# A change to a kernel

A Trainium2 kernel in raw Bass. Each change is traced through the code before it is run; then its result is given, and at the end why.

## The inputs

From the reference program:

~~~python
kernel_name = 'mk_xattn_ffn_d1_seqx_r8_d9cb2f'
~~~

The reference program's inputs, by name, type and shape:

~~~text
x: float32 [16, 128, 256]
ctx_2048: float32 [16, 128, 256]
mask_BxS2_ff1: float32 [16, 128]
L0_xattn_Wq: float32 [256, 256]
L0_xattn_bq: float32 [256]
L0_xattn_Wk: float32 [256, 256]
L0_xattn_bk: float32 [256]
L0_xattn_Wv: float32 [256, 256]
L0_xattn_bv: float32 [256]
L0_xattn_Wqf: float32 [64, 16]
L0_xattn_Wkf: float32 [64, 16]
L0_xattn_Wo: float32 [256, 256]
L0_xattn_bo: float32 [256]
L0_ffn_gate_w: float32 [256, 8]
L0_ffn_w1: float32 [8, 256, 896]
L0_ffn_w2: float32 [8, 896, 256]
L0_ffn_w3: float32 [8, 256, 896]
~~~

## The kernel

This version passes the check below. Parts that the changes do not touch are left out, as marked.

~~~python
from contextlib import ExitStack
import concourse.bass as bass
from concourse import mybir
P = 128
T, D = 2048, 256
NT = T // P
NPR = NT // 2
KD = D // P
NH, HD, FD = 16, 16, 64
HALF = NH * FD // KD
QUART = HALF // 2
PAIRS = NH // 2
AUG = HD + 1
E, M = 8, 896
MB = M // P
MC = M // 2
ROW = D + 2
CAP = T + P
PAD_AT = E * CAP
CUT = (0, 2, 6, 12, NT)
EARLY = ((0, 0, 5), (1, 0, 5), (1, P, 5), (0, P, 6))
AHEAD = len(EARLY)
LIMITS = {5: (P, 2 * P), 6: (2 * P, 2 * P)}
SURE = 2 * T // P
MOST = SURE + E + AHEAD
TILES = MOST + 2
W13, W2 = KD * M, MB * D
WALL = 2 * W13 + W2
PIECE = 896
PIECES = WALL // PIECE
# ... lines 31 to 39 left out
def build(nc, x, ctxT, maskT, wqT, bq, wkT, bk, wvT, bv, bdq, bdk, woT, bo, gate, w1, w2, w3, out):
    bucket = nc.dram_tensor("bucket", [PAD_AT + P, ROW], F32, kind="Internal").ap()
    with ExitStack() as stack:
        def sb(name, shape, dt=F32):
            return stack.enter_context(nc.sbuf_tensor(name, shape, dt))
        def sem(name):
            return stack.enter_context(nc.semaphore(name))
# ... lines 47 to 53 stand in the diff
        ones = sb("ones", [P, P], BF16)
        before = sb("before", [P, P], BF16)
        expert_no = sb("expert_no", [P, E])
# ... lines 57 to 59 left out
        next_free, short = sb("next_free", [P, E]), sb("short", [P, E])
        minus_half = sb("minus_half", [P, NT])
        pad_rows = sb("pad_rows", [P, ROW])
# ... lines 63 to 93 stand in the diff
        silu_first = sb("silu_first", [P, 1])
        prob = sb("prob", [P, 2, E])
        best, best_i, best_f = sb("best", [P, 2, 8]), sb("best_i", [P, 2, 8], U32), sb("best_f", [P, 2, 2])
# ... lines 97 to 105 left out
        tab_count = sb("tab_count", [1, E], I32)
# ... lines 107 to 113 left out
        tab_row, tab_expert, tab_first, tab_active = (
# ... lines 115 to 117 left out
        g_hi = halves[:, 0:M].rearrange("p (k n) -> p k n", n=P)
        g_lo = halves[:, M:2 * M].rearrange("p (k n) -> p k n", n=P)
        y = qf[:, 4:8, :]
        x_in = x_all[:, 0:4 * ROW].rearrange("p (u d) -> p u d", u=4)
# ... lines 122 to 128 left out
        wk_halves, wv_halves, wo_halves, bdk_halves, bdq_halves = (
            sem(n) for n in ("wk_halves", "wv_halves", "wo_halves", "bdk_halves", "bdq_halves"))
        c_hi_ready, c_lo_ready = sem("c_hi_ready"), sem("c_lo_ready")
        raw_loaded, hi_ready, expert_ready = sem("raw_loaded"), sem("hi_ready"), sem("expert_ready")
# ... lines 133 to 145 left out
        x2T_done, x2T_ready, logits_done = sem("x2T_done"), sem("x2T_ready"), sem("logits_done")
# ... lines 147 to 152 left out
        pad_stored, pads_first = [sem(f"pad_stored{i}") for i in range(3)], sem("pads_first")
        gate_pass = sem("gate_pass")
        x_in_loaded = [sem(f"x_in_loaded{i}") for i in range(4)]
        xT_done, x_hi_ready, x_lo_ready = sem("xT_done"), sem("x_hi_ready"), sem("x_lo_ready")
        h_done, silu_ready, g_ready = sem("h_done"), sem("silu_ready"), sem("g_ready")
        gT_done, g_hi_ready, g_lo_ready = sem("gT_done"), sem("g_hi_ready"), sem("g_lo_ready")
        y_done, y_ready, y_added = sem("y_done"), sem("y_ready"), sem("y_added")
        def settle(eng):
            eng.sem_inc(gate_pass, 1)
        def tiles_of_mixture(eng, step):
            for t in range(AHEAD, 8):
# ... lines 164 to 167 left out
            with eng.Fori(SURE // 4, MOST // 4) as r:
                def tile_if_used(i):
                    go = eng.value_load(tab_active[0:1, bass.ds(4 * r + i, 1)], min_val=0, max_val=1)
# ... lines 171 to 175 left out
        def last_tile(eng, drain):
            n = tiles_used(eng)
            for v in range(4):
                with eng.If(eng.value_load(tab_last[0:1, v:v + 1], min_val=0, max_val=1)):
# ... lines 180 to 183 left out
        def tiles_used(eng):
            return eng.value_load(tab_used[0:1, 0:1], min_val=0, max_val=MOST - SURE) + SURE
        def early(t):
            return isinstance(t, int) and t < AHEAD
        def rows_bank(t):
            return bank[4 if isinstance(t, int) and t < 2 else 7]
        def g_banks(t):
            return ((bank[4], 0, 4), (bank[6 if early(t) else 5], 4, MB))
        def out_bank(i):
            return bank[7 if i == NPR - 1 else 2]
        def weight_rows(e):
            return (
                (0, W13, w1[e].rearrange("(k p) m -> p k m", p=P), M),
                (W13, W13, w3[e].rearrange("(k p) m -> p k m", p=P), M),
                (2 * W13, W2, w2[e].rearrange("(k p) m -> p k m", p=P), D),
# ... lines 199 to 209 left out
        def _(sp):
            def load_x(i):
                a, b = CUT[i], CUT[i + 1]
# ... lines 213 to 220 stand in the diff
            def load_early(t):
                e, row, pairs = EARLY[t]
                for odd in range(2):
                    sp.wait_ge(scattered[odd], 64 * ((pairs + 1 - odd) // 2))
                sp.dma_start(x_in[:, t, :], bucket[e * CAP + row:e * CAP + row + P, :]).then_inc(x_in_loaded[t], 16)
            sp.dma_start(c_in[:], context(0)).then_inc(c_loaded, 16)
# ... lines 227 to 230 left out
            sp.dma_start(wq_s[:], wqT.rearrange("(k p) n -> p k n", p=P)).then_inc(wq_loaded, 16)
# ... lines 232 to 234 left out
            sp.dma_start(c_in[:], context(1)).then_inc(c_loaded, 16)
            sp.dma_start(wo_s, woT.rearrange("(k p) n -> p k n", p=P)).then_inc(wo_loaded, 16)
            sp.dma_start(bo_s[:], bo.to_broadcast([P, D])).then_inc(out_w_loaded, 16)
# ... lines 238 to 241 left out
            for e, row, _ in EARLY:
                sp.dma_start(bucket[e * CAP + row:e * CAP + row + P, :], pad_rows[:]).then_inc(pads_first, 16)
            sp.dma_start(out[T:T + P, :], pad_rows[:, 0:D]).then_inc(x2_stored[0], 16)
            sp.dma_start(bucket[PAD_AT:PAD_AT + P, :], pad_rows[:]).then_inc(pad_stored[1], 16)
# ... lines 246 to 249 left out
            sp.wait_ge(wo_halves, 2)
            load_expert(0)
            for i in range(NPR):
                if i >= 2:
                    store_x2(i - 2)
                if i == 5:
                    sp.wait_ge(expert_ready, 1)
                    load_expert(1)
                if i + 2 < NPR:
                    sp.wait_ge(c_lo_ready, i + 2)
                    sp.dma_start(c_in[:], context(i + 2)).then_inc(c_loaded, 16)
# ... lines 261 to 263 left out
            sp.wait_ge(expert_ready, 2)
            load_expert(2)
# ... lines 266 to 289 stand in the diff
            def inverse_root(r, var, half, step_sem, done):
                pool.tensor_scalar(r[0], var, EPS, None, ALU.add).then_inc(step_sem, 1)
                pool.wait_ge(step_sem, done + 1)
                pool.tensor_tensor(r[1], r[0], half, ALU.pow).then_inc(step_sem, 1)
                pool.wait_ge(step_sem, done + 2)
                pool.tensor_tensor(r[2], r[1], r[1], ALU.mult).then_inc(step_sem, 1)
                pool.wait_ge(step_sem, done + 3)
                pool.tensor_tensor(r[3], r[2], r[0], ALU.mult).then_inc(step_sem, 1)
                pool.wait_ge(step_sem, done + 4)
                pool.tensor_scalar(r[2], r[3], -0.5, 1.5, ALU.mult, ALU.add).then_inc(step_sem, 1)
                pool.wait_ge(step_sem, done + 5)
                pool.tensor_tensor(r[4], r[1], r[2], ALU.mult).then_inc(step_sem, 1)
            def inverse_roots_x(c):
                a, b = CUT[c], CUT[c + 1]
                pool.wait_ge(mv_ready, b)
                inverse_root([rs1[:, i, a:b] for i in range(5)], mv[:, a:b, 1], minus_half[:, a:b], rs1_step, 6 * c)
# ... lines 306 to 308 left out
            def low_context(i):
                pool.wait_ge(c_hi_ready, i + 1)
                pool.tensor_tensor(c_lo[:], c_in[:], c_hi[:].bitcast(F32), ALU.subtract).then_inc(c_lo_ready, 1)
            def add_out_bias(i):
# ... lines 313 to 316 left out
                pool.tensor_tensor(both, both, bo_s[:].rearrange("p (n d) -> p n d", n=1).to_broadcast([P, 2, D]),
# ... lines 318 to 323 left out
            def scatter(i):
                if i == 0:
                    pool.wait_ge(pads_first, 16 * AHEAD)
# ... lines 327 to 330 left out
                for o in range(2):
                    for k in range(2):
                        pool.indirect_dma_start(out=bucket, out_offset=bass.IndirectOffsetOnAxis(ap=slot[:, o, k:k + 1], axis=0),
                                                in_=rows[i % 2][:, o, k, :], in_offset=None).then_inc(scattered[i % 2], 16)
            def low_piece(e, j):
                pool.wait_ge(hi_ready, PIECES * e + j + 1)
                at = (e % 2) * WALL + j * PIECE
                last = pool.tensor_tensor(w_lo[:, at:at + PIECE], raw[:, j * PIECE:(j + 1) * PIECE],
                                          w_hi[:, at:at + PIECE].bitcast(F32), ALU.subtract)
                if j == PIECES - 1:
                    last.then_inc(expert_ready, 1)
            pool.memset(pad_rows[:], 0.0).then_inc(zeroed, 1)
# ... lines 343 to 350 left out
            pool.memset(v_aug[:], 1.0)
            pool.memset(kv[:], 0.0)
            pool.iota(pad_rows[:, D:D + 1].bitcast(U32), pattern=[[0, 1]], base=T, channel_multiplier=1).then_inc(consts_ready, 1)
            low_context(0)
            inverse_roots_x(0)
# ... lines 356 to 358 left out
            pool.iota(expert_base[:], pattern=[[CAP, E]], base=0, channel_multiplier=0, allow_small_or_imprecise_dtypes=True)
            pool.iota(steps[:], pattern=[[0, E], [P, NT]], base=0, channel_multiplier=0, allow_small_or_imprecise_dtypes=True)
            for i in LIMITS:
                pool.memset(limit[i][:, 2:E], 0.0)
                for e in range(2):
                    pool.memset(limit[i][:, e:e + 1], float(e * CAP + LIMITS[i][e]))
            pool.memset(cap_step[:, 0:1], float(CAP))
            pool.memset(cap_step[:, 1:2], float(CAP - 2 * P))
            pool.memset(cap_step[:, 2:E], float(CAP))
            pool.iota(tile_no[:], pattern=[[1, TILES]], base=-AHEAD, channel_multiplier=0,
                      allow_small_or_imprecise_dtypes=True).then_inc(consts_ready, 1)
            inverse_roots_x(1)
            low_context(1)
            add_out_bias(0)
# ... lines 373 to 382 stand in the diff
                    token_numbers(i - 2)
                if i + 1 < NPR:
# ... lines 385 to 387 left out
                    low_piece(0, 2 * i - 4)
                    low_piece(0, 2 * i - 3)
# ... lines 390 to 397 stand in the diff
                if tile_live(t, -1):
                    pool.wait_ge(y_added, 16 * t)
                if not isinstance(t, int):
                    settle(pool)
                pool.indirect_dma_start(out=out, out_offset=bass.IndirectOffsetOnAxis(ap=x_in[:, v, D:D + 1].bitcast(U32), axis=0),
                                        in_=y[:, v, :], in_offset=None, compute_op=ALU.add).then_inc(y_added, 16)
            def mix(t, u):
                if not tile_live(t, -1):
                    return
                first = pool.value_load(tab_first[0:1, bass.ds(t, 1)], min_val=0, max_val=1)
                def low_halves(parts):
                    with pool.If(first):
                        e = pool.value_load(tab_expert[0:1, bass.ds(t, 1)], min_val=1, max_val=E - 2)
                        at = pool.snap(((e + 1) % 2) * WALL)
                        for i in parts:
                            pool.wait_ge(hi_ready, PIECES * e + (PIECES + 2 * i + 2))
                            last = low_part(at, i)
                        if i == 2:
                            last.then_inc(expert_ready, 1)
# ... lines 417 to 435 left out
            pool.wait_ge(y_added, 16 * n)
        @block.tensor
        def _(pe):
# ... lines 439 to 443 left out
            def project_keys(i):
                pe.wait_ge(c_lo_ready, i + 1)
                if i == 0:
                    pe.wait_ge(wk_halves, 2)
                else:
                    pe.wait_ge(xnT_ready, i + 1)
                for h in range(KD):
                    for k in range(KD):
                        last = halves_product(bank[4][:, h * 2 * P:(h + 1) * 2 * P],
                                              (wk_hi[:, k, h * P:(h + 1) * P], wk_lo[:, k, h * P:(h + 1) * P]),
                                              (c_hi[:, k, :], c_lo[:, k, :]), k == 0, k == KD - 1)
                last.then_inc(k_done, 1)
            def project_queries(i):
# ... lines 457 to 461 left out
                for h in range(KD):
                    for k in range(KD):
                        last = nc.tensor.matmul(bank[5][:, h * 2 * P:(h + 1) * 2 * P], wq_s[:, k, h * P:(h + 1) * P],
                                                xnT[:, k, :], start=(k == 0), stop=(k == KD - 1))
                last.then_inc(q_done, 1)
            def key_features(i):
# ... lines 468 to 474 left out
                for o in range(2):
                    for h in range(KD):
                        for part in range(3):
                            for g in range(2):
                                at = slice(64 * g, 64 * g + 64)
                                last = nc.tensor.matmul(bank[2 * o + g][:, h * 2 * P:(h + 1) * 2 * P],
                                                        (kT_lo if part == 1 else kT_hi)[at, h, o * P:(o + 1) * P],
                                                        (bdk_lo if part == 2 else bdk_hi)[at, :],
# ... lines 483 to 485 left out
            def query_features(i):
                pe.wait_ge(qT_lo_ready, i + 1)
                pe.wait_ge(kf_ready, 4 * (i + 1))
                if i == 0:
                    pe.wait_ge(bdq_halves, 2)
                for h in range(KD):
                    for part in range(3):
                        for r in range(4):
                            at = slice(32 * r, 32 * r + 32)
                            last = nc.tensor.matmul(bank[r][:, h * 2 * P:(h + 1) * 2 * P],
                                                    (bdq_lo if part == 2 else bdq_hi)[at, :],
                                                    (qT_lo if part == 1 else qT_hi)[at, h, :],
                                                    start=(part == 0), stop=(part == 2))
                            if h == KD - 1 and part == 2:
                                last.then_inc(qf_done, 1)
            def project_values(i):
                pe.wait_ge(kT_lo_ready, i + 1)
                if i == 0:
                    pe.wait_ge(wv_halves, 2)
                for o in range(2):
                    for k in range(KD):
                        last = halves_product(bank[4][:, o * D:(o + 1) * D],
                                              (c_hi[:, k, o * P:(o + 1) * P], c_lo[:, k, o * P:(o + 1) * P]),
                                              (wv_hi[:, k, :], wv_lo[:, k, :]), k == 0, k == KD - 1)
                last.then_inc(v_done, 1)
            def transpose_x(i):
                pe.wait_ge(xn_ready, i + 1)
                if i > 0:
                    pe.wait_ge(v_ready, i)
                b = bank[7] if i == 0 else bank[4]
                for o in range(2):
                    for k in range(KD):
                        at = k * 2 * P + o * P
                        last = nc.tensor.transpose(b[:, at:at + P], xn[:, o, k * P:(k + 1) * P], ident[:])
                last.then_inc(tr_done, 1)
            def transpose_x2(i):
# ... lines 522 to 526 left out
                for o in range(2):
                    for k in range(KD):
                        at = k * 2 * P + o * P
                        last = nc.tensor.transpose(bank[5][:, at:at + P], rows[i % 2][:, o, 0, k * P:(k + 1) * P], ident[:])
                last.then_inc(x2T_done, 1)
            def gather(i, o):
# ... lines 533 to 540 left out
                for j in range(PAIRS):
                    for half in range(2):
                        last = nc.tensor.matmul(bank[6 + o][half * FD:(half + 1) * FD, j * AUG:(j + 1) * AUG],
                                                kf[:, o, (2 * j + half) * FD:(2 * j + half + 1) * FD],
                                                v_m[:, o, 2 * j + half, :], start=True, stop=True)
                last.then_inc(kv_done, 1)
            def read(i, o):
                pe.wait_ge(kv_ready, 2 * i + o + 1)
                pe.wait_ge(qf_ready, 4 * (i + 1))
                for j in range(PAIRS):
                    last = nc.tensor.matmul(bank[6 + o][:, j * 2 * AUG:(j + 1) * 2 * AUG], qf[:, j, o * P:(o + 1) * P],
                                            kv[:, o, j, :], start=True, stop=True)
                if o == 1:
                    last.then_inc(qkv_done, 1)
            def logits(i):
# ... lines 556 to 558 left out
                for o in range(2):
                    for k in range(KD):
                        for half in range(2):
                            at = o * P + half * (P // 2)
                            last = nc.tensor.matmul(bank[5][half * (P // 2):(half + 1) * (P // 2), o * E:(o + 1) * E],
                                                    x2T[:, k, at:at + P // 2], gate_s[:, k, :],
                                                    start=(k == 0), stop=(k == KD - 1))
                last.then_inc(logits_done, 1)
            def transpose_attention(i):
                pe.wait_ge(att_ready, i + 1)
                for o in range(2):
                    for k in range(KD):
                        at = k * 2 * P + o * P
                        last = nc.tensor.transpose(bank[7][:, at:at + P],
                                                   att[:, o].rearrange("p h d -> p (h d)")[:, k * P:(k + 1) * P], ident[:])
                last.then_inc(attT_done, 1)
            def project_attention(i):
                pe.wait_ge(attT_lo_ready, i + 1)
                if i == 0:
                    pe.wait_ge(wo_halves, 2)
                if i + 1 < NPR:
                    pe.wait_ge(qf_ready, 4 * (i + 1) + 1)
                for o in range(2):
                    for k in range(KD):
                        last = halves_product(out_bank(i)[:, o * D:(o + 1) * D],
                                              (attT_hi[:, k, o * P:(o + 1) * P], attT_lo[:, k, o * P:(o + 1) * P]),
                                              (wo_hi[:, k, :], wo_lo[:, k, :]), k == 0, k == KD - 1)
                last.then_inc(proj_done, 1)
            def rank(i):
                pe.wait_ge(chosen_ready, i + 1)
                pe.wait_ge(exp_ready, i + 1)
                if i >= 1:
                    pe.wait_ge(counted_step, 2 * i)
                so_far = counted[i % 2]
                nc.tensor.matmul(bank[5][:, 0:E], before[:], chosen[:, 0, :], start=True, stop=False)
                nc.tensor.matmul(bank[5][:, 0:E], ones[:], so_far[:], start=False, stop=True)
                nc.tensor.matmul(bank[5][:, E:2 * E], before[:], chosen[:, 1, :], start=True, stop=False)
                nc.tensor.matmul(bank[5][:, E:2 * E], ones[:], chosen[:, 0, :], start=False, stop=False)
                last = nc.tensor.matmul(bank[5][:, E:2 * E], ones[:], so_far[:], start=False, stop=True)
                if i in LIMITS:
                    last = nc.tensor.matmul(bank[5][:, 2 * E:3 * E], ones[:], so_far[:], start=True, stop=True)
                if i == NPR - 1:
                    nc.tensor.matmul(bank[5][:, 2 * E:3 * E], ones[:], so_far[:], start=True, stop=False)
                    nc.tensor.matmul(bank[5][:, 2 * E:3 * E], ones[:], chosen[:, 0, :], start=False, stop=False)
                    last = nc.tensor.matmul(bank[5][:, 2 * E:3 * E], ones[:], chosen[:, 1, :], start=False, stop=True)
                last.then_inc(rank_done, 1)
            pe.wait_ge(consts_ready, 1)
# ... lines 606 to 620 stand in the diff
                    transpose_x(i + 1)
                key_features(i)
                read(i - 1, 1)
                if i >= 2:
                    transpose_x2(i - 2)
                query_features(i)
                if i >= 2:
                    logits(i - 2)
                transpose_attention(i - 1)
                if i + 1 < NPR:
                    project_keys(i + 1)
# ... lines 632 to 639 stand in the diff
                    pe.wait_ge(v_ready, NPR)
                if isinstance(t, int) and t == 2:
                    pe.wait_ge(x2_ready, NPR)
                for k in range(KD):
                    last = nc.tensor.transpose(rows_bank(t)[:, k * P:(k + 1) * P], x_in[:, u, k * P:(k + 1) * P], ident[:])
                last.then_inc(xT_done, 1)
            def slot_at(t):
                if early(t):
                    return EARLY[t][0], EARLY[t][0] % 2 * WALL
                e = pe.value_load(tab_expert[0:1, bass.ds(t, 1)], min_val=0, max_val=E - 1)
                return e, pe.snap((e % 2) * WALL)
            def hidden(t, c):
                e, at = slot_at(t)
                if c == 0:
                    pe.wait_ge(x_lo_ready, t + 1)
                    pe.wait_ge(expert_ready, e + 1)
                if isinstance(t, int) and t == 0 and c == 0:
                    pe.wait_ge(x2_ready, NPR - 1)
                for k in range(KD):
                    for part, stationary in enumerate((x_hi, x_lo)):
                        for b, of in ((c, 0), (2 + c, W13)):
                            for w in ((w_hi, w_lo) if part == 0 else (w_hi,)):
                                last = nc.tensor.matmul(bank[b][:, 0:MC], stationary[:, k, :],
                                                        w[:, bass.ds(at + (of + k * M + c * MC), MC)],
                                                        start=(k == 0 and part == 0 and w is w_hi),
                                                        stop=(k == KD - 1 and part == 1))
# ... lines 666 to 675 stand in the diff
                                                    w[:, bass.ds(at + (2 * W13 + k * D), D)],
                                                    start=(k == 0 and part == 0 and w is w_hi),
                                                    stop=(k == MB - 1 and part == 1))
                last.then_inc(y_done, 1)
            def g_transposes(t):
                for i, (b, first, end) in enumerate(g_banks(t)):
                    if early(t):
# ... lines 683 to 686 left out
                    for k in range(first, end):
                        if k in (0, MC // P):
                            pe.wait_ge(g_ready, 2 * t + (1 if k == 0 else 2))
                        at = (k - first) * P
                        last = nc.tensor.transpose(b[:, at:at + P], g[:, k * P:(k + 1) * P], ident[:])
                    last.then_inc(gT_done, 1)
            def mix(t, u):
                for c in range(2):
                    hidden(t, c)
                x_transposes(t + 1, (u + 1) % 4)
# ... lines 697 to 704 stand in the diff
            transpose_x2(NPR - 2)
            x_transposes(1, 1)
# ... lines 707 to 712 left out
            rank(NPR - 2)
# ... lines 714 to 720 left out
            rank(NPR - 1)
# ... lines 722 to 734 left out
        def _(act):
            def high_weights(loaded, n, hi, of, ready):
                act.wait_ge(loaded, n)
                nc.scalar.copy(hi, of).then_inc(ready, 1)
            def high_context(i):
                act.wait_ge(c_loaded, 16 * (i + 1))
                if i > 0:
                    act.wait_ge(v_done, i)
                nc.scalar.copy(c_hi[:], c_in[:]).then_inc(c_hi_ready, 1)
            def add_bias(b, dst, bias, done, ready, i):
                act.wait_ge(done, i + 1)
# ... lines 746 to 749 left out
            def masked_values(i):
                act.wait_ge(v_ready, i + 1)
                if i > 0:
                    act.wait_ge(kv_done, 2 * i)
                for o in range(2):
                    s = 2 * i + o
                    nc.scalar.activation(v_m[:, o].rearrange("p h c -> p (h c)"), v_aug[:, o].rearrange("p h c -> p (h c)"),
                                         ACT.Copy, scale=mask_s[:, s:s + 1]).then_inc(v_m_ready, 1)
# ... lines 758 to 762 left out
            def query_features(i, r):
                act.wait_ge(qf_done, 4 * i + 4)
                nc.scalar.activation(qf[:].rearrange("p (h r) n -> p r h n", r=4)[:, r],
                                     bank[r][:].rearrange("p (h n) -> p h n", h=KD), ACT.Relu).then_inc(qf_ready, 1)
            def evacuate_transposes(i):
                act.wait_ge(tr_done, i + 1)
                b = bank[7] if i == 0 else bank[4]
                nc.scalar.copy(flat(xnT), b[:]).then_inc(xnT_ready, 1)
            def evacuate_x2(i):
                act.wait_ge(x2T_done, i + 1)
                nc.scalar.copy(flat(x2T), bank[5][:]).then_inc(x2T_ready, 1)
# ... lines 774 to 779 left out
            def high_attention(i):
                act.wait_ge(attT_done, i + 1)
                nc.scalar.copy(flat(attT_hi), bank[7][:]).then_inc(attT_ready, 1)
            def evacuate_kv(i, o):
                act.wait_ge(kv_done, 2 * i + o + 1)
                for half in range(2):
                    lo = half * FD
                    last = nc.scalar.copy(kv[lo:lo + FD, o, :, half * AUG:(half + 1) * AUG],
                                          bank[6 + o][lo:lo + FD, 0:PAIRS * AUG].rearrange("p (j c) -> p j c", c=AUG))
                last.then_inc(kv_ready, 1)
            def high_piece(e, j):
                act.wait_ge(raw_loaded, 48 * (e + 1))
                at = (e % 2) * WALL + j * PIECE
                nc.scalar.copy(w_hi[:, at:at + PIECE], raw[:, j * PIECE:(j + 1) * PIECE]).then_inc(hi_ready, 1)
# ... lines 794 to 798 left out
            high_context(0)
            act.dma_start(bv_s[:], bv.to_broadcast([P, D])).then_inc(v_bias_loaded, 16)
            for dst, src in ((bq_s, bq), (mask_s, maskT)):
                act.dma_start(dst[:], src).then_inc(q_bias_loaded, 16)
            high_weights(wv_loaded, 16, wv_hi, wv_s, wv_halves)
            act.wait_ge(k_bias_loaded, 16)
            add_bias(4, kT_hi, bk_s, k_done, kT_ready, 0)
# ... lines 806 to 819 stand in the diff
            for i in range(1, NPR):
                if 2 <= i <= 4:
# ... lines 822 to 826 left out
                if i + 1 < NPR:
                    high_context(i + 1)
                masked_values(i)
                add_bias(5, qT_hi, bq_s, q_done, qT_ready, i)
                if i + 1 < NPR:
                    evacuate_transposes(i + 1)
# ... lines 833 to 836 left out
                query_features(i, 2)
# ... lines 838 to 842 left out
                for r in (0, 1, 3):
                    query_features(i, r)
                for o in range(2):
                    evacuate_kv(i, o)
            def load(t, u):
                at = act.value_load(tab_row[0:1, bass.ds(t, 1)], min_val=0, max_val=PAD_AT)
                if tile_live(t, -4):
                    act.wait_ge(y_added, 16 * (t - 3))
                act.dma_start(x_in[:, u, :], bucket[bass.ds(at, P), :]).then_inc(x_in_loaded[u], 16)
            def evacuate_x(t):
                act.wait_ge(xT_done, t + 1)
                nc.scalar.copy(x_hi.rearrange("p k n -> p (k n)"), rows_bank(t)[:, 0:D]).then_inc(x_hi_ready, 1)
            def evacuate_y(t, v):
                act.wait_ge(y_done, t + 1)
                if tile_live(t, -4):
                    act.wait_ge(y_added, 16 * (t - 3))
                nc.scalar.activation(y[:, v, :], bank[6][:, 0:D], ACT.Copy, scale=x_in[:, v, D + 1:ROW]).then_inc(y_ready, 1)
            def high_halves(first, t, part, slot_free):
                with act.If(first):
                    e = act.value_load(tab_expert[0:1, bass.ds(t, 1)], min_val=1, max_val=E - 2)
                    slot_free()
                    act.wait_ge(raw_loaded, 48 * e + 96)
# ... lines 865 to 871 stand in the diff
                    act.wait_ge(x2_stored[0], 16 * 7)
                nc.scalar.activation(silu[:, c, :], bank[c][:, 0:MC], ACT.Silu).then_inc(silu_ready, 1)
            def high_g(t):
                for i, (b, k, end) in enumerate(g_banks(t)):
                    act.wait_ge(gT_done, 2 * t + (i + 1))
                    nc.scalar.copy(g_hi[:, k:end, :].rearrange("p k n -> p (k n)"), b[:, 0:(end - k) * P]).then_inc(g_hi_ready, 1)
            def mix(t, u):
                first = act.value_load(tab_first[0:1, bass.ds(t, 1)], min_val=0, max_val=1)
# ... lines 880 to 908 left out
            silus(3, 0)
            evacuate_y(2, 2)
# ... lines 911 to 917 stand in the diff
                evacuate_y(n - 1, v)
                ahead = (v + 2) % 4
                act.wait_ge(x_in_loaded[ahead], 4 * (n + 1 - ahead) + 16)
# ... lines 921 to 923 left out
        def _(dve):
# ... lines 925 to 932 left out
            def normalise(i):
# ... lines 934 to 937 left out
                for o in range(2):
                    s = 2 * i + o
                    last = nc.vector.tensor_scalar(xn[:, o, :], x_all[:, s * D:(s + 1) * D], mv[:, s, 0:1], rs1[:, 4, s:s + 1],
                                                   ALU.subtract, ALU.mult)
                last.then_inc(xn_ready, 1)
            def low_weights(ready, lo, of, hi):
                dve.wait_ge(ready, 1)
                nc.vector.tensor_tensor(lo, of, hi.bitcast(F32), ALU.subtract).then_inc(ready, 1)
            def low_channels(lo, hi, of, bias, ready, done, i):
                dve.wait_ge(ready, i + 1)
                for h in range(KD):
                    last = nc.vector.scalar_tensor_tensor(out=lo[:, h, :], in0=of[:, h * 2 * P:(h + 1) * 2 * P],
                                                          scalar=bias[:, h:h + 1], in1=hi[:, h, :].bitcast(F32),
                                                          op0=ALU.add, op1=ALU.subtract)
                last.then_inc(done, 1)
            def values(i):
                dve.wait_ge(v_done, i + 1)
                if i == 0:
                    dve.wait_ge(v_bias_loaded, 16)
                    dve.wait_ge(consts_ready, 1)
                else:
                    dve.wait_ge(v_m_ready, 2 * i)
                nc.vector.tensor_tensor(v_aug[:, :, :, 0:HD], bank[4][:].rearrange("p (o h d) -> p o h d", o=2, d=HD),
                                        bv_s[:].rearrange("p (o h d) -> p o h d", o=1, d=HD).to_broadcast([P, 2, NH, HD]),
                                        ALU.add).then_inc(v_ready, 1)
# ... lines 963 to 975 left out
            def normalise2(i):
# ... lines 977 to 979 left out
                for o in range(2):
                    s = 2 * i + o
                    last = nc.vector.tensor_scalar(
                        rows[i % 2][:, o, :, 0:D],
                        x_all[:, s * D:(s + 1) * D].rearrange("p (k d) -> p k d", k=1).to_broadcast([P, 2, D]),
                        mv2[:, o, 0:1], rs2[:, 4, o:o + 1], ALU.subtract, ALU.mult)
                last.then_inc(xn2_ready, 1)
            def attend(i):
                dve.wait_ge(qkv_done, i + 1)
                o = twin[:].rearrange("p (o n) -> p o n", o=2)[:, :, 0:NH * AUG].rearrange("p o (h c) -> p o h c", c=AUG)
                nc.vector.tensor_scalar(den[:], o[:, :, :, HD:AUG].rearrange("p o h c -> p o (h c)"), 1e-8, None,
# ... lines 991 to 996 left out
                nc.vector.tensor_tensor(att[:], o[:, :, :, 0:HD],
                                        rden[:].rearrange("p o (h c) -> p o h c", c=1).to_broadcast([P, 2, NH, HD]),
                                        ALU.mult).then_inc(att_ready, 1)
            def low_attention(i):
                dve.wait_ge(attT_ready, i + 1)
                nc.vector.tensor_tensor(flat(attT_lo), bank[7][:], flat(attT_hi).bitcast(F32), ALU.subtract).then_inc(attT_lo_ready, 1)
            def maxima(i):
                dve.wait_ge(logits_done, i + 1)
# ... lines 1005 to 1022 left out
            def choices(i):
                n = 7 * i
                dve.wait_ge(top_step, n + 4)
                nc.vector.tensor_copy(best_f[:], best_i[:, :, 0:2]).then_inc(top_step, 1)
                dve.wait_ge(top_step, n + 5)
                nc.vector.reciprocal(inv_top[:], top_sum[:]).then_inc(top_step, 1)
                dve.wait_ge(top_step, n + 6)
                if i == 0:
                    dve.wait_ge(consts_ready, 2)
                nc.vector.tensor_tensor(
                    pick[:].rearrange("p o k e -> p (o k) e"),
                    expert_no[:].rearrange("p (n e) -> p n e", n=1).to_broadcast([P, 4, E]),
                    best_f[:].rearrange("p o (k e) -> p (o k) e", e=1).to_broadcast([P, 4, E]),
                    ALU.is_equal).then_inc(slot_step, 1)
                dve.wait_ge(slot_step, 3 * i + 1)
                if i >= 1:
                    dve.wait_ge(counted_step, 2 * i)
                nc.vector.tensor_tensor(chosen[:], pick[:, :, 0, :], pick[:, :, 1, :], ALU.add).then_inc(chosen_ready, 1)
                dve.wait_ge(top_step, n + 7)
                nc.vector.tensor_tensor(rows[i % 2][:, :, :, D + 1:ROW].rearrange("p o k n -> p o (k n)"), best[:, :, 0:2],
                                        inv_top[:].rearrange("p (o k) -> p o k", k=1).to_broadcast([P, 2, 2]),
                                        ALU.mult).then_inc(weights_ready, 1)
# ... lines 1045 to 1079 left out
            def split_x(t):
                dve.wait_ge(x_hi_ready, t + 1)
                nc.vector.tensor_tensor(x_lo.rearrange("p k n -> p (k n)"), rows_bank(t)[:, 0:D],
                                        x_hi.rearrange("p k n -> p (k n)").bitcast(F32), ALU.subtract).then_inc(x_lo_ready, 1)
            def gates(t, c):
                dve.wait_ge(silu_ready, 2 * t + (c + 1))
                nc.vector.tensor_tensor(g[:, c * MC:(c + 1) * MC], bank[2 + c][:, 0:MC], silu[:, c, :],
                                        ALU.mult).then_inc(g_ready, 1)
# ... lines 1088 to 1097 stand in the diff
                split_x(t + 1)
                low_g(t)
            dve.wait_ge(wk_loaded, 16)
            nc.vector.tensor_copy(wk_hi, wk_s).then_inc(wk_halves, 1)
            low_weights(wk_halves, wk_lo, wk_s, wk_hi)
# ... lines 1103 to 1105 left out
            low_weights(bdk_halves, bdk_lo[:], bdk_s, bdk_hi[:])
# ... lines 1107 to 1109 left out
            low_weights(wv_halves, wv_lo, wv_s, wv_hi)
            statistics(CUT[1], CUT[2])
# ... lines 1112 to 1131 stand in the diff
                    normalise2(i - 2)
                if i in (3, 4):
                    statistics(CUT[3] + 2 * (i - 3), CUT[3] + 2 * (i - 2))
# ... lines 1135 to 1137 left out
                    maxima(i - 2)
                if i == 1:
                    statistics(CUT[2], CUT[2] + 3)
# ... lines 1141 to 1149 stand in the diff
            residual(NPR - 2)
            rank_slots(NPR - 3)
# ... lines 1152 to 1163 left out
            choices(NPR - 2)
# ... lines 1165 to 1173 left out
            nc.vector.tensor_tensor(n_moved[:], base(NPR - 1)[0:1, :], expert_base[0:1, :], ALU.subtract).then_inc(list_step, 1)
            best_two(NPR - 1)
            gates(2, 0)
            choices(NPR - 1)
# ... lines 1178 to 1180 left out
            done = [2]
            dve.wait_ge(list_step, 2)
            def link(ins):
                done[0] += 1
                ins.then_inc(list_step, 1)
                dve.wait_ge(list_step, done[0])
            def wide(a):
                return a.rearrange("a (o e) -> a o e", o=1).to_broadcast([1, TILES, E])
            nc.vector.tensor_copy(tab_count[:], n_row[:]).then_inc(list_ready, 1)
# ... lines 1190 to 1210 left out
            link(nc.vector.tensor_scalar(lists[:, 3, :], lists[:, 3, :], 2.0 * P, float(PAD_AT), ALU.add, ALU.min))
            nc.vector.tensor_copy(tab_row, lists[:, 3, :]).then_inc(list_ready, 1)
# ... lines 1213 to 1216 left out
            link(nc.vector.tensor_tensor(is_last, active[:, 0:MOST], active[:, 1:MOST + 1], ALU.subtract))
# ... lines 1218 to 1222 left out
            link(nc.vector.memset(lists[:, 4, 0:AHEAD + 1], 0.0))
            link(nc.vector.tensor_tensor(lists[:, 4, AHEAD + 1:TILES], lists[:, 1, AHEAD + 1:TILES], lists[:, 1, AHEAD:TILES - 1], ALU.subtract))
# ... lines 1225 to 1231 left out
def kernel(**inputs):
# ... lines 1233 to 1235 left out
    def block_diagonal(w):
        wide = np.zeros((P, HALF), w.dtype)
        for h in range(P // HD):
            wide[h * HD:(h + 1) * HD, h * FD:(h + 1) * FD] = w.T
        return wide
    i = {k: np.asarray(v) for k, v in inputs.items()}
    a = {
        "x": i["x"].reshape(T, D), "ctxT": i["ctx_2048"].reshape(T, D).T, "maskT": i["mask_BxS2_ff1"].T,
        "wqT": i["L0_xattn_Wq"].T, "bq": i["L0_xattn_bq"].reshape(KD, P).T,
        "wkT": i["L0_xattn_Wk"].T, "bk": i["L0_xattn_bk"].reshape(KD, P).T,
# ... lines 1246 to 1257 left out
~~~

## The check

Each version is built for the chip and then run in the instruction-level simulator with its race detector on. The run must end, and the outputs must be finite and agree with the reference within bounds. A version can fail by a data race, a semaphore race, a deadlock, NaN or inf, wrong values, a read of memory that it has not written, or a refusal by the build. The simulator fills memory that was never written with NaN and refuses most reads of bytes that still belong to an earlier tile.

## Change 1, to the kernel above

~~~diff
--- before.py
+++ after.py
@@ -47,7 +47,7 @@
         bank = [stack.enter_context(nc.psum_tensor(f"bank{i}", [P, 512], F32)) for i in range(6)]
         twin = stack.enter_context(nc.psum_tensor("twin", [P, 1024], F32))
         bank += [twin[:, 0:512], twin[:, 512:1024]]
-        raw = sb("raw", [P, WALL])
+        raw = sb("raw", [P, 2 * WALL])
         w_hi = sb("w_hi", [P, 2 * WALL], F32R)
         w_lo = sb("w_lo", [P, 2 * WALL], F32R)
         ident = sb("ident", [P, P])
@@ -63,31 +63,35 @@
         wk_s, wv_s, wo_s = (raw[:, i * KD * D:(i + 1) * KD * D].rearrange("p (k d) -> p k d", k=KD) for i in range(3))
         bdk_s = raw[:, 3 * KD * D:3 * KD * D + QUART]
         bdq_s = raw[:, 3 * KD * D + QUART:3 * KD * D + QUART + P]
-        wq_s = sb("wq_s", [P, KD, D])
+        lent = [WALL]
+        def lend(n):
+            lent[0] += n
+            return raw[:, lent[0] - n:lent[0]]
+        wq_s = lend(KD * D).rearrange("p (k d) -> p k d", k=KD)
         kv_halves = sb("kv_halves", [P, 4, KD, D], F32R)
         wk_hi, wk_lo, wv_hi, wv_lo = (kv_halves[:, i] for i in range(4))
         wo_hi, wo_lo = sb("wo_hi", [P, KD, D], F32R), sb("wo_lo", [P, KD, D], F32R)
         bdk_hi, bdk_lo = sb("bdk_hi", [P, QUART], F32R), sb("bdk_lo", [P, QUART], F32R)
         bdq_hi, bdq_lo = sb("bdq_hi", [P, P], F32R), sb("bdq_lo", [P, P], F32R)
         bq_s, bk_s = sb("bq_s", [P, KD]), sb("bk_s", [P, KD])
-        bv_s, bo_s = sb("bv_s", [P, D]), sb("bo_s", [P, D])
+        bv_s, bo_s = lend(D), lend(D)
         gate_s = sb("gate_s", [P, KD, E])
         mask_s = sb("mask_s", [P, NT])
         x_all = sb("x_all", [P, NT * D])
         stats, mv, rs1 = sb("stats", [P, NT, 6]), sb("mv", [P, NT, 2]), sb("rs1", [P, 5, NT])
         stats2, mv2, rs2 = sb("stats2", [P, 2, 6]), sb("mv2", [P, 2, 2]), sb("rs2", [P, 5, 2])
-        c_in = sb("c_in", [P, KD, 2 * P])
-        xn = sb("xn", [P, 2, D])
-        xnT = sb("xnT", [P, KD, 2 * P])
+        c_in = lend(KD * 2 * P).rearrange("p (k n) -> p k n", k=KD)
+        xn = lend(2 * D).rearrange("p (o d) -> p o d", o=2)
+        xnT = lend(KD * 2 * P).rearrange("p (k n) -> p k n", k=KD)
         c_hi, c_lo, qT_hi, qT_lo, kT_hi, kT_lo, attT_hi, attT_lo = (
             sb(n, [P, KD, 2 * P], F32R)
             for n in ("c_hi", "c_lo", "qT_hi", "qT_lo", "kT_hi", "kT_lo", "attT_hi", "attT_lo"))
-        v_aug, v_m = sb("v_aug", [P, 2, NH, AUG]), sb("v_m", [P, 2, NH, AUG])
+        v_aug, v_m = (lend(2 * NH * AUG).rearrange("p (o h c) -> p o h c", o=2, h=NH) for _ in range(2))
         qf, kf = sb("qf", [P, PAIRS, 2 * P]), sb("kf", [P, 2, NH * FD])
-        kv = sb("kv", [P, 2, PAIRS, 2 * AUG])
+        kv = lend(2 * PAIRS * 2 * AUG).rearrange("p (o j c) -> p o j c", o=2, j=PAIRS)
         den, rden = sb("den", [P, 2, NH]), sb("rden", [P, 2, NH])
-        att = sb("att", [P, 2, NH, HD])
-        x2T = sb("x2T", [P, KD, 2 * P])
+        att = lend(2 * NH * HD).rearrange("p (o h d) -> p o h d", o=2, h=NH)
+        x2T = lend(KD * 2 * P).rearrange("p (k n) -> p k n", k=KD)
         rows = [sb(f"rows{i}", [P, 2, 2, ROW]) for i in range(2)]
         neg_max = sb("neg_max", [P, 2])
         ex, ex_sum, inv_sum = sb("ex", [P, 2, E]), sb("ex_sum", [P, 2]), sb("inv_sum", [P, 2])
@@ -213,8 +217,11 @@
                 sp.dma_start(x_all[:, a * D:b * D].rearrange("p (n d) -> p n d", d=D),
                              x[a * P:b * P, :].rearrange("(n p) d -> p n d", p=P)).then_inc(x_loaded[i], 16)
             def load_expert(e):
+                place = WALL if e > 2 and e % 2 else 0
+                if e:
+                    sp.wait_ge(raw_loaded, 48 * e)
                 for at, n, src, width in weight_rows(e):
-                    sp.dma_start(raw[:, at:at + n].rearrange("p (k m) -> p k m", m=width), src).then_inc(raw_loaded, 16)
+                    sp.dma_start(raw[:, place + at:place + at + n].rearrange("p (k m) -> p k m", m=width), src).then_inc(raw_loaded, 16)
             def store_x2(i):
                 sp.wait_ge(x2_ready, i + 1)
                 sp.dma_start(two_rows(i), x_pair(i).rearrange("p (n d) -> p n d", d=D)).then_inc(x2_stored[i // 6], 16)
@@ -266,24 +273,29 @@
             store_x2(NPR - 2)
             load_early(3)
             store_x2(NPR - 1)
+            def pad(e):
+                n = sp.value_load(tab_count[0:1, e:e + 1], min_val=0, max_val=T)
+                sp.dma_start(bucket[bass.ds(n + e * CAP, P), :], pad_rows[:]).then_inc(pad_stored[min(e, 2)], 16)
+            def load_first(t):
+                at = sp.value_load(tab_row[0:1, t:t + 1], min_val=0, max_val=PAD_AT)
+                sp.wait_ge(y_added, 16 * (t - 3))
+                sp.dma_start(x_in[:, t % 4, :], bucket[bass.ds(at, P), :]).then_inc(x_in_loaded[t % 4], 16)
             sp.wait_ge(list_ready, 1)
-            for e in range(E):
-                n = sp.value_load(tab_count[0:1, e:e + 1], min_val=0, max_val=T)
-                done = pad_stored[0 if e == 0 else 1 if e < 4 else 2]
-                sp.dma_start(bucket[bass.ds(n + e * CAP, P), :], pad_rows[:]).then_inc(done, 16)
+            pad(0)
+            pad(1)
             for odd in range(2):
                 sp.wait_ge(scattered[odd], 32 * NPR)
             sp.wait_ge(list_ready, 3)
-            for t in range(AHEAD, AHEAD + 2):
-                at = sp.value_load(tab_row[0:1, t:t + 1], min_val=0, max_val=PAD_AT)
-                sp.wait_ge(y_added, 16 * (t - 3))
-                if t == AHEAD:
-                    sp.wait_ge(pad_stored[0], 16)
-                else:
-                    sp.wait_ge(pad_stored[1], 16 * 4)
-                sp.dma_start(x_in[:, t % 4, :], bucket[bass.ds(at, P), :]).then_inc(x_in_loaded[t % 4], 16)
-            for e in range(3, E):
-                sp.wait_ge(expert_ready, e)
+            sp.wait_ge(pad_stored[0], 16)
+            load_first(AHEAD)
+            for e in range(2, E):
+                pad(e)
+            sp.wait_ge(pad_stored[1], 16 * 2)
+            load_first(AHEAD + 1)
+            sp.wait_ge(logits_done, NPR)
+            load_expert(3)
+            for e in range(4, E):
+                sp.wait_ge(expert_ready, e - 1)
                 load_expert(e)
         @block.gpsimd
         def _(pool):
@@ -373,10 +385,6 @@
             for i in range(1, NPR):
                 if i >= 2:
                     inverse_roots_x2(i - 2)
-                if i == 2:
-                    inverse_roots_x(2)
-                if i == 5:
-                    inverse_roots_x(3)
                 if i >= 3:
                     scatter(i - 3)
                 if i >= 2:
@@ -390,8 +398,12 @@
                 if i >= 6:
                     for j in range(3):
                         low_piece(1, 3 * (i - 6) + j)
+                if i == 1:
+                    inverse_roots_x(2)
+                if i == 4:
+                    inverse_roots_x(3)
             def low_part(at, i):
-                return pool.tensor_tensor(w_lo[:, bass.ds(at + i * W13, W13)], raw[:, i * W13:(i + 1) * W13],
+                return pool.tensor_tensor(w_lo[:, bass.ds(at + i * W13, W13)], raw[:, bass.ds(at + i * W13, W13)],
                                           w_hi[:, bass.ds(at + i * W13, W13)].bitcast(F32), ALU.subtract)
             def add(t, v):
                 pool.wait_ge(y_ready, t + 1)
@@ -606,15 +618,17 @@
             project_keys(0)
             transpose_x(0)
             key_features(0)
+            project_values(0)
             project_queries(0)
-            project_values(0)
+            transpose_x(1)
             query_features(0)
-            transpose_x(1)
+            project_keys(1)
             gather(0, 0)
-            project_keys(1)
             gather(0, 1)
             for i in range(1, NPR):
                 project_values(i)
+                if i >= 3:
+                    rank(i - 3)
                 read(i - 1, 0)
                 project_queries(i)
                 if i + 1 < NPR:
@@ -632,8 +646,6 @@
                 gather(i, 0)
                 project_attention(i - 1)
                 gather(i, 1)
-                if 2 <= i < NPR - 1:
-                    rank(i - 2)
             def x_transposes(t, u):
                 pe.wait_ge(x_in_loaded[u], 16 * (t // 4 + 1))
                 if isinstance(t, int) and t == 0:
@@ -666,10 +678,13 @@
                 last.then_inc(h_done, 1)
             def output(t):
                 _, at = slot_at(t)
-                pe.wait_ge(g_lo_ready, t + 1)
                 if tile_live(t, -1):
                     pe.wait_ge(y_ready, t)
+                if early(t):
+                    pe.wait_ge(g_lo_ready, 2 * t + 2)
                 for k in range(MB):
+                    if not early(t) and k in (0, g_banks(t)[1][1]):
+                        pe.wait_ge(g_lo_ready, 2 * t + (1 if k == 0 else 2))
                     for part, stationary in enumerate((g_hi, g_lo)):
                         for w in ((w_hi, w_lo) if part == 0 else (w_hi,)):
                             last = nc.tensor.matmul(bank[6][:, 0:D], stationary[:, k, :],
@@ -697,8 +712,8 @@
                 output(t - 1)
                 g_transposes(t)
             x_transposes(0, 0)
+            read(NPR - 1, 0)
             rank(NPR - 3)
-            read(NPR - 1, 0)
             hidden(0, 0)
             read(NPR - 1, 1)
             hidden(0, 1)
@@ -806,14 +821,16 @@
             evacuate_transposes(0)
             for b in range(4):
                 key_features(0, b)
+            high_context(1)
             act.wait_ge(q_bias_loaded, 32)
+            masked_values(0)
             add_bias(5, qT_hi, bq_s, q_done, qT_ready, 0)
-            high_context(1)
-            masked_values(0)
-            for r in (2, 0, 1, 3):
+            evacuate_transposes(1)
+            for r in (2, 0):
                 query_features(0, r)
-            evacuate_transposes(1)
             add_bias(4, kT_hi, bk_s, k_done, kT_ready, 1)
+            for r in (1, 3):
+                query_features(0, r)
             evacuate_kv(0, 0)
             evacuate_kv(0, 1)
             high_weights(wo_loaded, 16, wo_hi[:], wo_s, wo_halves)
@@ -865,7 +882,7 @@
                     at = act.snap(((e + 1) % 2) * WALL)
                     for i in range(2):
                         of = part * W13 + i * PIECE
-                        nc.scalar.copy(w_hi[:, bass.ds(at + of, PIECE)], raw[:, of:of + PIECE]).then_inc(hi_ready, 1)
+                        nc.scalar.copy(w_hi[:, bass.ds(at + of, PIECE)], raw[:, bass.ds(at + of, PIECE)]).then_inc(hi_ready, 1)
             def silus(t, c):
                 act.wait_ge(h_done, 2 * t + (c + 1))
                 if isinstance(t, int) and t == 0 and c == 0:
@@ -911,7 +928,7 @@
             silus(3, 1)
             high_g(3)
             evacuate_x(4)
-            act.wait_ge(pad_stored[2], 16 * (E - 4))
+            act.wait_ge(pad_stored[2], 16 * (E - 2))
             act.wait_ge(list_ready, 7)
             tiles_of_mixture(act, mix)
             def drain(n, v):
@@ -1088,10 +1105,9 @@
             def low_g(t):
                 for i, (b, k, end) in enumerate(g_banks(t)):
                     dve.wait_ge(g_hi_ready, 2 * t + (i + 1))
-                    last = nc.vector.tensor_tensor(g_lo[:, k:end, :].rearrange("p k n -> p (k n)"), b[:, 0:(end - k) * P],
-                                                   g_hi[:, k:end, :].rearrange("p k n -> p (k n)").bitcast(F32),
-                                                   ALU.subtract)
-                last.then_inc(g_lo_ready, 1)
+                    nc.vector.tensor_tensor(g_lo[:, k:end, :].rearrange("p k n -> p (k n)"), b[:, 0:(end - k) * P],
+                                            g_hi[:, k:end, :].rearrange("p k n -> p (k n)").bitcast(F32),
+                                            ALU.subtract).then_inc(g_lo_ready, 1)
             def mix(t, u):
                 for c in range(2):
                     gates(t, c)
@@ -1112,20 +1128,21 @@
             dve.wait_ge(bdq_loaded, 64)
             nc.vector.tensor_copy(bdq_hi[:], bdq_s).then_inc(bdq_halves, 1)
             low_weights(bdq_halves, bdq_lo[:], bdq_s, bdq_hi[:])
+            values(0)
             normalise(1)
             dve.wait_ge(q_bias_loaded, 32)
             low_channels(qT_lo, qT_hi, bank[5], bq_s, qT_ready, qT_lo_ready, 0)
-            values(0)
-            low_weights(wo_halves, wo_lo[:], wo_s, wo_hi[:])
             low_channels(kT_lo, kT_hi, bank[4], bk_s, kT_ready, kT_lo_ready, 1)
             for i in range(1, NPR):
                 if i >= 2:
                     residual(i - 2)
                     statistics2(i - 2)
+                values(i)
                 if i >= 3:
                     rank_slots(i - 3)
                     slots(i - 3)
-                values(i)
+                if i == 1:
+                    low_weights(wo_halves, wo_lo[:], wo_s, wo_hi[:])
                 if i + 1 < NPR:
                     normalise(i + 1)
                 if i >= 2:
@@ -1141,9 +1158,10 @@
                 low_attention(i - 1)
                 if i >= 2:
                     best_two(i - 2)
-                    choices(i - 2)
                 if i + 1 < NPR:
                     low_channels(kT_lo, kT_hi, bank[4], bk_s, kT_ready, kT_lo_ready, i + 1)
+                if i >= 2:
+                    choices(i - 2)
                 if i == 1:
                     statistics(CUT[2] + 3, CUT[3])
             split_x(0)
~~~

### Trace

1. The hunks, in order.
- `raw` grows from `[P, WALL]` to `[P, 2 * WALL]`.
- `lend` carves `wq_s`, `bv_s`, `bo_s`, `c_in`, `xn`, `xnT`, `v_aug`, `v_m`, `kv`, `att`, `x2T` out of `raw[:, WALL:]`.
- `load_expert`: odd experts above 2 go to `place = WALL`; new wait `raw_loaded >= 48 * e`.
- SP tail: `pad`, `load_first`, new grouping of `pad_stored`; `load_expert(3)` behind `logits_done >= NPR`; experts 4 to 7 behind `expert_ready >= e - 1`.
- Pool: `inverse_roots_x(2)` and `(3)` move to the ends of trips 1 and 4; `low_part` reads `raw` at `at + i * W13`.
- PE prologue reordered (banks 4, 5, 0-3, 6, 7); `rank(i - 3)` at the head of the loop replaces `rank(i - 2)` at its end (bank 5).
- `output` waits on `g_lo_ready` in two steps; `read(NPR - 1, 0)` moves ahead of `rank(NPR - 3)`.
- ACT prologue reordered; `high_halves` reads `raw` at `at + of`; `pad_stored[2]` wait becomes `16 * (E - 2)`.
- DVE: `low_g` increments per bank; `values`, the `wo` `low_weights` and `choices` move.

2. Space. W13 = 2·896 = 1792, W2 = 7·256 = 1792, WALL = 5376. Lent elements: 512 + 256 + 256 + 512·3 + 544·2 + 544 + 512 + 512 = 5216, so `lent` ends at 10592 ≤ 10752. Growth is 5376 − 5216 = 160 floats, 640 bytes a partition; the total cannot be formed. Every slice is plain F32 in SBUF, a legal operand for Pool, PE and DMA, and each keeps its old writer, including `pool.memset(v_aug[:], 1.0)` and `pool.memset(kv[:], 0.0)`.

3. Count of `rank`. Old loop: i = 2..6 gives rank(0..4). New loop: i = 3..7 gives rank(0..4). The tail still issues rank(5), (6), (7), so `rank_done` counts match.

4. Does expert 3 overwrite lent buffers still in use? The DMA covers `raw[:, 5376:10752]` and waits on `logits_done >= 8`.
- `x2T`: last read is logits(7) itself.
- `wq_s`, `xn`, `xnT`, `v_m`, `kv`, `att`: PE reads these. logits(7) needs x2 of pair 7, which follows `project_attention(7)`, `transpose_attention(7)` and `read(7, ·)`. The Trainium skill ("PSUM — Partial Sum Buffer") states that matmuls start and complete in program order, so these reads end first.
- `c_in`: `low_context(7)` increments `c_lo_ready`, which `project_keys(7)` waits on, at PE trip 6.
- `bv_s`, `v_aug`: `values(7)` → `v_ready` → `masked_values(7)` → `v_m_ready`; the waits of `gather` are left out.
- `bo_s`: `add_out_bias(7)` feeds `residual(7)`; those waits are left out.
The printed parts of each chain lead into `logits_done`.

5. Raw halves of later experts. `load_expert(4)` has place 0 and waits for `expert_ready >= 3`. The increments come in order for experts 0, 1, 2, so the low pieces of expert 2 have read the low half. Expert 5 at WALL waits for 4, which covers expert 3. Each low part waits on `hi_ready`, so ACT's reads of that half are done too. `high_halves` with table expert e prepares e + 1 at `((e + 1) % 2) * WALL`: e = 1 gives 0 (expert 2, place 0); e = 2 gives WALL (expert 3, place WALL); e = 6 gives WALL (expert 7). Expert 1 stays at place 0, where `high_piece` and `low_piece` read. All agree.

6. `raw_loaded`. Two loads might now be in flight while ACT waits on `48 * e + 96`. The Trainium skill ("DMA: Bandwidth & Descriptors") warns that a later DMA's completions can fill an earlier wait on a shared semaphore. `sp.wait_ge(raw_loaded, 48 * e)` holds load e until all earlier loads have landed: load 3 is issued at 144, load 7 at 336. A wait for 144 is then met only by loads 0-2.

7. Pads. `pad_stored[0]` receives pad(0): 16. `pad_stored[1]` receives the `PAD_AT` rows and pad(1): 32, matching `16 * 2`. `pad_stored[2]` receives e = 2..7: 96 = `16 * (E - 2)`. All three waits are full counts. Does `load_first(5)` read rows that pads 2 and 3 are writing, now that those are unwaited? Experts 0 and 1 have 256 rows consumed early, and `tab_row` adds `2.0 * P`. If expert 0 holds more than 384 rows, tiles 4 and 5 both lie in expert 0, which `pad_stored[0]` covers; the mean load is 2·2048/8 = 512. With one remaining tile, tile 5 lies in expert 1 and is covered. Whether very small counts for both reach expert 2 is open. The table arithmetic is left out.

8. `g_lo_ready`. `low_g(t)` now gives 2t+1 after blocks 0-3 and 2t+2 after blocks 4-6. For early t, the second g bank is bank 6, which `output` writes; the wait for `2 * t + 2` precedes the first matmul, so no conflict arises. For later t the g banks are 4 and 5. k = 0 waits for 2t+1 and k = `g_banks(t)[1][1]` = 4 waits for 2t+2, so PE writes bank 6 while DVE reads bank 5. `g_transposes(t + 1)` follows `output(t)` and therefore both waits.

9. Prologue, bank 4. `project_values(0)` waits for `kT_lo_ready >= 1`, the last reader of the keys. `transpose_x(1)` waits for `v_ready >= 1`; DVE issues `values(0)` before `normalise(1)`. `project_keys(1)` waits for `xnT_ready >= 2`, the evacuation of bank 4, and for `c_lo_ready >= 2`. `high_context(1)` waits for `v_done >= 1`, which PE now gives before `project_queries(0)`. `evacuate_transposes(1)` overwrites `xnT`; its `tr_done >= 2` comes after `project_queries(0)` on PE. `add_bias(4, …, 1)` overwrites `kT_hi` after `k_done >= 2`, which follows `key_features(0)`. No cycle: ACT's `query_features(0, r)` needs `qf_done`, issued before `project_keys(1)`.

10. Bank 5 in the loop. rank(i−3) now sits before `project_queries(i)`. Earlier bank-5 readers: the logits(i−3) readers are covered by `chosen_ready` and `exp_ready`. The `qT_lo` reader of trip i−1 is covered by `query_features(i - 1)`. `project_queries(i)` must wait for `rank_slots(i - 3)`, as it had to in the old order where rank(i−3) ended trip i−1; its waits are left out. Cycle test for i = 3: rank(0) needs choices(0), which DVE issues in trip 2 after `low_channels(kT…, 3)`; that needs `project_keys(3)` from PE trip 2. DVE's `values(3)` needs only `project_values(3)`, which is ahead of rank(0). `counted_step >= 2 * i` comes from left-out code.

11. Remaining moves. `project_attention(0)` waits for `wo_halves >= 2`, given in DVE trip 1 after `values(1)`; ACT's half comes after `evacuate_kv(0, 1)`, with no dependence on it. `inverse_roots_x(2)` waits for `mv_ready >= 12`, given at the end of DVE trip 1, after `low_channels(kT…, 2)`. That needs `low_context(2)`, whose loop line under `if i + 1 < NPR` is left out and precedes the end of Pool trip 1. `inverse_roots_x(3)` needs 16 from DVE trip 4 and serves `normalise(6)` in trip 5. `read(7, 0)` carries its own `kv_ready` and `qf_ready` waits.

12. No printed line shows a fault. The riskiest new access is the expert-3 DMA over the lent half, closed by `sp.wait_ge(logits_done, NPR)`. Residual risks are the left-out waits around bank 5, tile 5 against pads 2-3, and 640 extra bytes. The version is expected to pass.

Verdict before the run: it passes the check (chance of passing: 72 in 100).

### Result

The version passed the check. It also gave the right result on a Trainium2 chip.

## Why change 1 passed

A near version failed with a data race:

~~~text
PsumBankConflict: PSUM bank conflict (core 0): PE WRITE(twin) and the earlier Activation READ(twin) both use PSUM bank 6, partitions 0-31, and nothing orders them: the earlier instruction is Activation instruction #216 and engine PE is only synchronized with Activation instructions through #215.
Prior Instruction I-8859 : ACT TensorCopy wait:S[gT_done]>=2 out=[dt.float32r@kv_halves_set+512:[[2048, 128], [1, 384]]] in=[dt.float32@twin_set:[[1024, 128], [1, 384]]]  update:S[g_hi_ready]++1
[cut]
~~~

From that version to this one:

~~~diff
--- before.py
+++ after.py
@@ -681,6 +681,8 @@
                 if tile_live(t, -1):
                     pe.wait_ge(y_ready, t)
+                if early(t):
+                    pe.wait_ge(g_lo_ready, 2 * t + 2)
                 for k in range(MB):
-                    if k in (0, g_banks(t)[1][1]):
+                    if not early(t) and k in (0, g_banks(t)[1][1]):
                         pe.wait_ge(g_lo_ready, 2 * t + (1 if k == 0 else 2))
                     for part, stationary in enumerate((g_hi, g_lo)):
~~~

The most fragile place is `output(t)`, whose wait on `g_lo_ready` this change splits in two. For an early tile (t < 4), `g_banks` puts g blocks 4-6 in `bank[6]`, and `output` accumulates into `bank[6][:, 0:D]`. The Trainium skill ("PSUM — Partial Sum Buffer") states the rule: two engines must not touch one bank and quadrant unordered.

`if early(t): pe.wait_ge(g_lo_ready, 2 * t + 2)` stands before the first matmul. It is met only after DVE's second subtract in `low_g`, which waits `g_hi_ready >= 2t + 2`, the completion of ACT's second copy in `high_g`. Both readers of bank 6 are then done.

The near version lacked that line, so k = 0 waited only for 2t + 1. Its message names ACT's copy I-8859, waiting `gT_done>=2` (t = 0, second bank) over 384 columns = (7 − 4)·128, with PE synchronized only through #215 against #216. The message is cut before it names the PE write. The two versions differ only in the waits of `output`, so the write is the k = 0 matmul of `output(0)`. Before the change, `g_lo_ready >= t + 1` counted one increment after both subtracts. For later tiles the g banks are 4 and 5, so the split wait is safe.

The expert-3 load over the lent half of `raw` is held by `sp.wait_ge(logits_done, NPR)`.

The trace in hindsight. The forecast was right. Step 8 decided it: it saw that early tiles share bank 6 between `g_banks` and `output`, and closed this with the `2 * t + 2` wait. One statement in step 10 is false: `values(3)` does not need only `project_values(3)`, because it also waits `v_m_ready >= 6`, given by `masked_values(2)`. That call waits `v_ready >= 3` and `kv_done >= 4`, both given before rank(0), so these waits add no cycle. Step 12 ranked the expert-3 DMA as riskiest, while the near version broke at bank 6. Steps 4, 7, 10 and 11 rested on left-out lines: the waits of `gather` and `residual`, the row table, the waits of `project_queries`, and the Pool loop. The result settles the 640 extra bytes and, for these inputs, the bank 5 waits.

To carry over. When one semaphore wait before a matmul group is split into per-part waits, check for every tile index whether the group's output PSUM bank is also a source bank of a later part. Where it is, the first matmul must be ordered after that part's readers of the same bank and quadrant, here by awaiting the full count.
